# A change to a kernel

A Trainium2 kernel in Tile. Each change is traced through the code before it is run; then its result is given, and at the end why.

## The inputs

From the reference program:

~~~python
kernel_name = 'mk_seq_preln_d1_jaxref_r4_85541d'
_drawn_inputs = setup_inputs
def setup_inputs(seed: int=0):
    np.random.seed(seed)
    _w = jnp.asarray
    def _L0_attn_setup():
        import jax, jax.numpy as jnp
        import numpy as np
        B, T, D, H = (64, 128, 256, 256)
        key = jax.random.key(seed)
        k1, k2, k3 = jax.random.split(key, 3)
        scale = 0.02
        return {'x': jax.random.normal(k1, (B, T, D), dtype=jnp.float32), 'Wi': jax.random.normal(k2, (H, D), dtype=jnp.float32) * scale, 'bi': jnp.zeros((H,), dtype=jnp.float32), 'Wh': jax.random.normal(k3, (H, H), dtype=jnp.float32) * scale, 'bh': jnp.zeros((H,), dtype=jnp.float32)}
    _L0_attn_in = _L0_attn_setup()
    def _L0_ffn_setup():
        import jax, jax.numpy as jnp
        import numpy as np
        B, T, D = (4, 512, 256)
        H, DH, E, SEL = (8, 64, 5, 2)
        def _topk_mask(logits, k):
            _, idx = jax.lax.top_k(logits, k)
            return jnp.sum(jax.nn.one_hot(idx, logits.shape[-1], dtype=logits.dtype), axis=-2)
        key = jax.random.key(seed)
        ks = jax.random.split(key, 7)
        s = 0.02
        x = jax.random.normal(ks[0], (B, T, D), dtype=jnp.float32)
        Wq = jax.random.normal(ks[1], (D, H * DH), dtype=jnp.float32) * s
        Wk = jax.random.normal(ks[2], (D, H * DH), dtype=jnp.float32) * s
        Ws = jax.random.normal(ks[3], (D, H * E), dtype=jnp.float32) * s
        Wd = jax.random.normal(ks[4], (D, H * E), dtype=jnp.float32) * s
        Wv = jax.random.normal(ks[5], (E, D, DH), dtype=jnp.float32) * s
        Wo = jax.random.normal(ks[6], (E, DH, D), dtype=jnp.float32) * s
        return {'x': x, 'Wq': Wq, 'Wk': Wk, 'Ws': Ws, 'Wd': Wd, 'Wv': Wv, 'Wo': Wo}
    _L0_ffn_in = _L0_ffn_setup()
    _d = {'L0_attn_x': _L0_attn_in['x'], 'L0_attn_Wi': _L0_attn_in['Wi'], 'L0_attn_bi': _L0_attn_in['bi'], 'L0_attn_Wh': _L0_attn_in['Wh'], 'L0_attn_bh': _L0_attn_in['bh'], 'L0_ffn_Wq': _L0_ffn_in['Wq'], 'L0_ffn_Wk': _L0_ffn_in['Wk'], 'L0_ffn_Ws': _L0_ffn_in['Ws'], 'L0_ffn_Wd': _L0_ffn_in['Wd'], 'L0_ffn_Wv': _L0_ffn_in['Wv'], 'L0_ffn_Wo': _L0_ffn_in['Wo']}
    _x0 = _d['L0_attn_x']
    _d['L0_attn_x'] = jax.random.normal(jax.random.fold_in(jax.random.key(seed), 1), (2, 2048, 256), dtype=_x0.dtype)
    del _x0
    return _d
def setup_inputs(seed=0):
    import zlib
    import numpy as np
    out = dict(_drawn_inputs(seed))
    spreads = {'L0_attn_bi': (0.0, 0.1), 'L0_attn_bh': (0.0, 0.1)}
    factors = {'L0_ffn_Wq': 8.0,
     'L0_ffn_Wk': 8.0,
     'L0_ffn_Ws': 7.448,
     'L0_ffn_Wd': 5.795,
     'L0_ffn_Wv': 2.752,
     'L0_ffn_Wo': 2.773}
    for name, (base, spread) in spreads.items():
        noise = np.random.default_rng([zlib.crc32(name.encode()), seed]).standard_normal(out[name].shape)
        drawn = base * np.exp(spread * noise) if base else spread * noise
        out[name] = jnp.asarray(drawn.astype(out[name].dtype))
    for name, factor in factors.items():
        out[name] = (out[name] * factor).astype(out[name].dtype)
    return out
~~~

## The kernel

This version passes the check below. Parts that the changes do not touch are left out, as marked.

~~~python
from contextlib import ExitStack
import concourse.bass as bass
import concourse.tile as tile
from concourse import mybir
from concourse.masks import make_identity
from concourse._compat import with_exitstack
F32 = mybir.dt.float32
I32 = mybir.dt.int32
AF = mybir.ActivationFunctionType
ALU = mybir.AluOpType
AX = mybir.AxisListType
P = 128
EPS = 1e-5
PSUM = bass.MemoryType.PSUM
@with_exitstack
def rnn_then_switchhead_kernel(
# ... lines 17 to 28 left out
    Wo: bass.AP,
    out: bass.AP,
):
    nc = tc.nc
    B, T, D = x.shape
    E, _, DH = Wv.shape
    H = Wq.shape[1] // DH
    KC = D // P
    NCH = T // P
    NP = H // 2
    QB = 512
    NQ = T // QB
    QS = QB // P
    ED = E * DH
    HE = H * E
    SCALE = float(DH) ** -0.5
    const = ctx.enter_context(tc.tile_pool(name="const", bufs=1))
    keep = ctx.enter_context(tc.tile_pool(name="keep", bufs=1))
    rw = ctx.enter_context(ExitStack())
    rconst = rw.enter_context(tc.tile_pool(name="rconst", bufs=1))
    xt = []
    for c in range(NCH):
        t = rconst.tile([P, B, D], F32, tag=f"x{c}", name=f"x{c}")
# ... lines 52 to 58 stand in the diff
            out=xt[c], in_=x.rearrange("b (n s) d -> s n b d", s=NCH)[c]
        )
    load_x(0)
    wi = rconst.tile([P, KC, D], F32, name="wi")
    wh = rconst.tile([P, KC, D], F32, name="wh")
    bias = rconst.tile([P, 2, KC], F32, name="bias")
    bsum = rconst.tile([P, KC], F32, name="bsum")
    nc.scalar.dma_start(out=wi, in_=WiT.rearrange("(c p) h -> p c h", p=P))
    nc.scalar.dma_start(out=wh, in_=WhT.rearrange("(c p) h -> p c h", p=P))
    with nc.allow_non_contiguous_dma(reason="two columns of biases"):
        nc.scalar.dma_start(out=bias[:, 0, :], in_=bi.rearrange("(c p) -> p c", p=P))
        nc.scalar.dma_start(out=bias[:, 1, :], in_=bh.rearrange("(c p) -> p c", p=P))
    ident = const.tile([P, P], F32, name="ident")
# ... lines 72 to 94 stand in the diff
    nc.vector.memset(unit, 1.0)
    den_low = const.tile([P, B * H * NQ], F32, name="den_low")
    xT_of = [keep.tile([P, KC, T], F32, name=f"xT{b}") for b in range(B)]
    gates_of = [keep.tile([P, NCH, 2 * HE], F32, name=f"gates{b}") for b in range(B)]
    gl_of = {}
    def new_logits(b, k):
        gl_of[b, k] = keep.tile([P, NCH // 2, 2 * HE], F32, tag=f"gl{k}", name=f"gl{b}_{k}")
    def stats(dst, src):
        nc.vector.bn_stats(dst[0], src)
        nc.vector.bn_aggr(dst[1], dst[0])
    def roots(pool, var, n, nm):
        got = {}
        def begin():
            v = pool.tile([P, n], F32, tag="rt_v", name=f"v{nm}")
            nc.vector.tensor_scalar(v, var, EPS, None, ALU.add)
            half = pool.tile([P, n], I32, tag="rt_i", name=f"i{nm}")
            nc.vector.tensor_scalar(half, v.bitcast(I32), 1, None, ALU.logical_shift_right)
            y = pool.tile([P, n], I32, tag="rt_y", name=f"y{nm}")
            nc.vector.tensor_scalar(y, half, -1.0, float(0x5F3759DF), ALU.mult, ALU.add)
            got["v"], got["y"] = v, y.bitcast(F32)
        def better(k):
            v, y = got["v"], got["y"]
            a = pool.tile([P, n], F32, tag="rt_a", name=f"a{nm}_{k}")
# ... lines 118 to 135 left out
    HN = NCH // 2
# ... lines 137 to 139 left out
    def choose(pool, scratch, b, c0, nm):
        G = 8 * 2 * H
        got = {}
        def pair(d):
            if d == 1:
                got[0] = pool.tile([P, G, E], F32, tag="rank", bufs=1, name=f"rank{nm}")
            rank = got[0]
            if d == 1:
                nc.scalar.copy(rank, base.unsqueeze(1).to_broadcast([P, G, E]))
            g = gl_of[b, c0 // HN].rearrange("p c (g e) -> p (c g) e", e=E)
            w = E - d
            above = scratch([P, G, w], f"ge{nm}_{d}")
            nc.vector.tensor_tensor(above, g[:, :, 0:w], g[:, :, d:], ALU.is_ge)
            nc.vector.tensor_tensor(rank[:, :, d:], rank[:, :, d:], above, ALU.add)
            nc.vector.tensor_tensor(rank[:, :, 0:w], rank[:, :, 0:w], above, ALU.subtract)
        def settle():
            sg = scratch([P, 8, HE], f"sg{nm}")
            nc.scalar.activation(sg, gl_of[b, c0 // HN][:, :, 0:HE], AF.Sigmoid)
            gt = gates_of[b][:, c0 : c0 + 8, :]
            nc.vector.tensor_scalar(
                gt.rearrange("p c (g e) -> p (c g) e", e=E), got[0], 1.5, None, ALU.is_lt
            )
            nc.vector.tensor_tensor(gt[:, :, 0:HE], gt[:, :, 0:HE], sg, ALU.mult)
        return [lambda d=d: pair(d) for d in range(1, E)] + [settle]
    TOL = 4 * 2.0**-23
    S0 = 2
    apart = const.tile([P, 1], F32, name="apart")
    IN = [(0, 2), (2, 2), (4, 4), (8, 4), (12, 4)]
    OUT = [(0, 8), (8, 4), (12, 4)]
    with tc.tile_pool(name="prep", bufs=2) as pp, tc.tile_pool(
        name="lna", bufs=2
    ) as lnp, tc.tile_pool(name="step", bufs=2) as sp, tc.tile_pool(
        name="ps_f", bufs=2, space=PSUM
    ) as ps_f, tc.tile_pool(name="ps_h", bufs=1, space=PSUM) as ps_h, tc.manual_schedule():
# ... lines 174 to 183 left out
                st = lnp.tile([P, 6], F32, tag="st", name=f"sta{c}_{b}")
# ... lines 185 to 191 left out
            nb = lnp.tile([P, n * B], F32, tag="nb", name=f"nba{g}")
# ... lines 193 to 197 left out
            xn = pp.tile([P, B, D], F32, tag="xn", bufs=3, name=f"xn{c}")
# ... lines 199 to 220 left out
            tp = ps_f.tile([P, KC, B, P], F32, tag="tp", name=f"tpa{c}")
# ... lines 222 to 286 left out
        mv2 = lnp.tile([P, NCH, 2], F32, tag="mv2", bufs=1, name="mv2")
        root_of = {}
        def residual(c):
            tp = ps_f.tile([P, B, KC, P], F32, tag="tp", name=f"tpb{c}")
# ... lines 291 to 297 left out
            st = lnp.tile([P, 6], F32, tag="st2", name=f"stb{c}")
            stats((st, mv2[:, c, :]), xt[c][:, 0, :])
            g = group_out[c]
            c0, n = OUT[g]
# ... lines 302 to 307 left out
            nb = lnp.tile([P, n], F32, tag="nb2", name=f"nbb{g}")
            offset(nb, m[:, :, 0], got["y"])
            root_of[g] = (got["y"], nb)
        def norm(c):
            g = group_out[c]
            r, nb = root_of[g]
            k = c - OUT[g][0]
            xn = pp.tile([P, D], F32, tag="xn2", bufs=4, name=f"xn2_{c}")
# ... lines 316 to 324 left out
        def turn(c):
            xn = made.pop(("n", c))
            tp = ps_f.tile([P, KC, P], F32, tag="px", name=f"tpc{c}")
# ... lines 328 to 330 left out
        def logits(c):
            if c % HN == 0:
                new_logits(0, c // HN)
            pg = ps_h.tile([P, 2 * HE], F32, tag="pg", name=f"pg{c}")
# ... lines 335 to 343 left out
        def compare():
# ... lines 345 to 347 left out
            good = sp.tile([P, KC, B, NS], F32, tag="good", bufs=1, name="good")
            nc.vector.tensor_scalar(good, off, TOL, None, ALU.is_le)
            nc.vector.scalar_tensor_tensor(good, off, -TOL, good, ALU.is_ge, ALU.mult)
            count = sp.tile([P, 1], F32, tag="count", bufs=1, name="count")
            nc.vector.tensor_reduce(
                count, good.rearrange("p c b n -> p (c b n)"), AX.X, ALU.add
            )
            nc.vector.tensor_scalar(apart, count, float(N) - 0.5, None, ALU.is_lt)
        jobs = {}
        for c in range(NCH):
            k = 9 + c // 2 if c < 8 else max(OUT[group_out[c]][0] + OUT[group_out[c]][1] + 1, 9 + c // 2)
            k += (c % 2) if c >= 12 else 0
            jobs.setdefault(k, []).append((norm, c))
            jobs.setdefault(k + 1, []).append((turn, c))
            jobs.setdefault(k + 2, []).append((logits, c))
        for k in range(max(jobs) + 1):
            if k < S:
                step_b(k)
            if 1 <= k <= S:
                residual(k - 1)
            for f, c in jobs.get(k, []):
# ... lines 369 to 399 stand in the diff
            for g in range(4):
                o, d0 = g // 2, h * DH + g % 2 * R
                nc.tensor.matmul(
                    pk[g * R : (g + 1) * R],
                    lhsT=wk[:, kc, d0 : d0 + R],
                    rhs=xc[:, kc, c0 // 2 : (c0 + HC) // 2, o, :],
                    start=kc == 0,
                    stop=kc == KC - 1,
                    tile_position=(0, g * R),
                )
# ... lines 410 to 416 stand in the diff
                nc.tensor.matmul(
                    pq[g * R : (g + 1) * R, :],
                    lhsT=wq[:, kc, d0 : d0 + R],
                    rhs=xT_of[b][:, kc, n * QB : (n + 1) * QB],
                    start=kc == 0,
                    stop=kc == KC - 1,
                    tile_position=(0, g * R),
                )
        q = ap.tile([P, QB], F32, tag="q", name=f"q{i}_{part}")
        qs = ap.tile([P, QB], F32, tag="qs", name=f"qs{i}_{part}")
        nc.scalar.mul(q, pq, -SCALE)
        nc.sync.dma_start(out=qs[0:DH, :], in_=q[DH:P, :])
# ... lines 429 to 465 stand in the diff
        pr = xq_of.pop(("p", i, part))
        nc.vector.tensor_reduce(v_of[i][:, 4 * part : 4 * part + 4, :], pr, AX.X, ALU.add)
# ... lines 468 to 474 stand in the diff
                nc.tensor.matmul(
                    ss[g * R : (g + 1) * R, o, :],
                    lhsT=k_of[i][half, c, g * R : (g + 1) * R],
                    rhs=q_of[i, n][o][half, :],
                    start=True,
                    stop=True,
                    tile_position=(o * DH, g * R),
                )
        return ss
    def stage(t, ss):
        u, c = t // HC, t % HC
        if c == 0:
            part_of[u] = ap.tile([P, HC], F32, tag="part", name=f"part{u}")
        p = ap.tile([P, 2, QB], F32, tag="p", bufs=RING, name=f"p{t}")
        nc.vector.tensor_scalar(
            p, ss, 1.0, None, ALU.mult, ALU.min, accum_out=part_of[u][:, c : c + 1]
        )
        ring[t] = p
        if c == HC - 1:
# ... lines 494 to 517 stand in the diff
        if c == 0:
            o_of[u] = ps_o.tile([P, QH], F32, tag="o", name=f"o{u}")
        for o in range(2):
            for g in range(2):
                nc.tensor.matmul(
                    o_of[u][g * DH : (g + 1) * DH, :],
                    lhsT=v_of[i][:, 2 * c + o, :],
                    rhs=ring[t][:, o, g * QH : (g + 1) * QH],
                    start=c == 0 and o == 0,
                    stop=c == HC - 1 and o == 1,
# ... lines 528 to 752 stand in the diff
    with tc.If(flag > 0):
        with tc.tile_pool(name="fr", bufs=1) as fr, tc.tile_pool(
            name="f2", bufs=2
        ) as f2, tc.tile_pool(name="ps_x", bufs=2, space=PSUM) as ps_x:
            def bank(shape, nm):
                return ps_x.tile(shape, F32, tag="x", name=nm)
            wia = fr.tile([P, KC, D], F32, name="wia")
            wha = fr.tile([P, KC, D], F32, name="wha")
            ba = fr.tile([P, 2, KC], F32, name="ba")
# ... lines 762 to 764 left out
            with nc.allow_non_contiguous_dma(reason="two columns of biases"):
                nc.sync.dma_start(out=ba[:, 0, :], in_=bi.rearrange("(c p) -> p c", p=P))
                nc.sync.dma_start(out=ba[:, 1, :], in_=bh.rearrange("(c p) -> p c", p=P))
            nc.vector.tensor_tensor(bs, ba[:, 0, :], ba[:, 1, :], ALU.add)
# ... lines 769 to 772 left out
            def rows_of(c, nm):
                xa = f2.tile([P, B, D], F32, tag="xa", name=f"xa{nm}{c}")
                nc.sync.dma_start(out=xa, in_=x.rearrange("b (n s) d -> s n b d", s=NCH)[c])
                return xa
            def normal(xa, nm):
                mv = f2.tile([P, B, 2], F32, tag="mva", name=f"mv{nm}")
                for b in range(B):
                    st = f2.tile([P, 6], F32, tag="sta", name=f"st{nm}_{b}")
# ... lines 781 to 784 left out
                xn = f2.tile([P, B, D], F32, tag="xna", name=f"xn{nm}")
# ... lines 786 to 795 left out
            for c in range(NCH):
                xn = normal(rows_of(c, "p"), f"fa{c}")
                tp = bank([P, KC, B, P], f"tpf{c}")
# ... lines 799 to 836 left out
            for k in range(2):
                for b in range(B):
                    new_logits(b, k)
                    for c in range(k * HN, (k + 1) * HN):
# ... lines 841 to 844 left out
                        tp = bank([P, KC, P], f"tpg{b}_{c}")
# ... lines 846 to 852 left out
                        st = f2.tile([P, 6], F32, tag="stb", name=f"stg{b}_{c}")
# ... lines 854 to 857 left out
                        xn = f2.tile([P, D], F32, tag="xnb", name=f"xng{b}_{c}")
                        nc.vector.tensor_scalar(
                            xn, xa, mv[:, 0, 0:1], got["y"], ALU.subtract, ALU.mult
                        )
                        tq = bank([P, KC, P], f"tph{b}_{c}")
                        for kc in range(KC):
                            nc.tensor.transpose(
                                tq[:, kc, :], xn[:, kc * P : (kc + 1) * P], ident
                            )
                        nc.vector.tensor_copy(xT_of[b][:, :, c * P : (c + 1) * P], tq)
                        pg = bank([P, 2 * HE], f"pgf{b}_{c}")
                        pv = bank([P, E, DH], f"pvf{b}_{c}")
                        for kc in range(KC):
                            nc.tensor.matmul(
                                pg,
                                lhsT=xT_of[b][:, kc, c * P : (c + 1) * P],
                                rhs=wsd[:, kc, :],
                                start=kc == 0,
                                stop=kc == KC - 1,
                            )
                        for kc in range(KC):
# ... lines 879 to 885 stand in the diff
                        nc.scalar.copy(gl_of[b, k][:, c % HN, :], pg)
                        xe = f2.tile([P, DH, E], F32, tag="xe", name=f"xe{b}_{c}")
                        nc.scalar.copy(xe, pv.rearrange("p e k -> p k e"))
                        nc.sync.dma_start(out=xvd[b, c // 4][:, c % 4], in_=xe)
                    for f in choose(f2, bank, b, k * HN, f"f{b}_{k}"):
                        f()
        with tc.tile_pool(name="rows", bufs=1) as rows, tc.tile_pool(
            name="row2", bufs=2
        ) as row2, tc.tile_pool(name="ps_a", bufs=1, space=PSUM) as ps_a, tc.tile_pool(
            name="ps_b", bufs=2, space=PSUM
        ) as ps_b:
            for b in range(B):
                nc.sync.dma_start(out=gd[:, :, b, :], in_=gates_of[b])
                ya = rows.tile([P, NCH, E, DH], F32, tag="ya", name=f"ya{b}")
                nc.vector.memset(ya, 0.0)
                with tc.For_i(0, H, 1) as h:
                    wqk = rows.tile([P, 2, KC, DH], F32, tag="wqk", name=f"wqk{b}")
                    gv = rows.tile([P, NCH, E], F32, tag="gv", name=f"gv{b}")
                    gm = rows.tile([P, NCH, E], F32, tag="gm", name=f"gm{b}")
                    for j, W in enumerate((Wq, Wk)):
# ... lines 906 to 925 left out
                    for j, f in enumerate((SCALE, 1.0)):
                        for n in range(NQ):
                            pj = ps_b.tile([DH, QB], F32, tag="pj", name=f"pj{b}_{j}_{n}")
# ... lines 929 to 937 left out
                    for c in range(NCH):
# ... lines 939 to 956 left out
                        for j in range(NCH):
                            pt = ps_b.tile([P, P], F32, tag="pj", name=f"pt{b}_{c}_{j}")
                            nc.tensor.transpose(pt, ea[:, j * P : (j + 1) * P], ident)
                            eT = row2.tile([P, P], F32, tag="eT", name=f"eT{b}_{c}_{j}")
                            nc.scalar.copy(eT, pt)
                            nc.tensor.matmul(
# ... lines 963 to 966 left out
                                stop=j == NCH - 1,
                            )
                        ra = row2.tile([P, 1], F32, tag="ra", name=f"ra{b}_{c}")
                        nc.vector.reciprocal(ra, da)
                        mra = row2.tile([P, E], F32, tag="mra", name=f"mra{b}_{c}")
                        nc.vector.tensor_scalar(mra, gm[:, c, :], ra, None, ALU.mult)
                        pra = row2.tile([P, E, DH], F32, tag="pra", name=f"pra{b}_{c}")
                        nc.vector.tensor_tensor(
                            pra,
                            oa.unsqueeze(1).to_broadcast([P, E, DH]),
                            mra.unsqueeze(2).to_broadcast([P, E, DH]),
                            ALU.mult,
# ... lines 979 to 1000 stand in the diff
def kernel(
    L0_attn_x,
    L0_attn_Wi,
    L0_attn_bi,
    L0_attn_Wh,
    L0_attn_bh,
    L0_ffn_Wq,
    L0_ffn_Wk,
# ... lines 1009 to 1012 left out
):
# ... lines 1014 to 1016 left out
    ins = {
        "x": L0_attn_x,
        "WiT": np.asarray(L0_attn_Wi).T,
        "bi": L0_attn_bi,
        "WhT": np.asarray(L0_attn_Wh).T,
# ... lines 1022 to 1042 left out
~~~

## The check

Each version is built for the chip and then run in the instruction-level simulator with its race detector on. The run must end, and the outputs must be finite and agree with the reference within bounds. A version can fail by a data race, a semaphore race, a deadlock, NaN or inf, wrong values, a read of memory that it has not written, or a refusal by the build. The simulator fills memory that was never written with NaN and refuses most reads of bytes that still belong to an earlier tile. Tile gives a tile its slot at its first write; tiles of one tag take their slots in the order in which the code first writes them, while other ready work may be reordered; a deadlock over slots is found when the kernel is built. The race detector takes semaphore waits and drains, with what follows from them, as order. Queue order serves between TensorE's matmuls and transposes, except in the row-tile case below; on another engine it does not order a compute instruction's write after an earlier compute instruction's read, whatever the distance. It also counts as data races, when nothing orders them, two engines on one PSUM bank and 32-partition quadrant, reads included; two matmuls from different row tiles of one tiling mode into one bank and quadrant; and two Pool instructions in which different Q7 cores both read or both write the same 16 partitions, the cores being counted from each operand's start partition. A wait on an engine's compute instruction covers its earlier compute instructions. Most reads of SBUF or PSUM bytes last written under another tensor's name are refused, padding included.

## Change 1, to the kernel above

~~~diff
--- before.py
+++ after.py
@@ -52,7 +52,7 @@
         xt.append(t)
     dram = ctx.enter_context(tc.tile_pool(name="dram", bufs=1, space=bass.MemoryType.DRAM))
     x1d = dram.tile([NCH, P, B, D], F32, name="x1d")
-    yd = dram.tile([B, T // 512, P, 4, E, DH], F32, name="yd")
+    yd = dram.tile([B, T // 512, P, 2, E, 2, DH], F32, name="yd")
     xvd = dram.tile([B, NCH // 4, P, 4, DH, E], F32, name="xvd")
     def load_x(c):
         nc.sync.dma_start(
@@ -72,23 +72,22 @@
     make_identity(nc, ident)
     for c in range(1, NCH):
         load_x(c)
-    wsd = const.tile([P, KC, 2 * HE], F32, name="wsd")
+    wvg = const.tile([P, KC, ED + 2 * HE], F32, name="wvg")
+    wsd = wvg[:, :, ED:]
     nc.scalar.dma_start(out=wsd[:, :, 0:HE], in_=Ws.rearrange("(c p) g -> p c g", p=P))
     nc.scalar.dma_start(out=wsd[:, :, HE:], in_=Wd.rearrange("(c p) g -> p c g", p=P))
     wq = const.tile([P, KC, H * DH], F32, name="wq")
     wk = const.tile([P, KC, H * DH], F32, name="wk")
-    wv = const.tile([P, KC, E, DH], F32, name="wv")
-    wo = const.tile([P, (ED + P - 1) // P, D], F32, name="wo")
+    wo = const.tile([P, E, D], F32, name="wo")
     nc.sync.dma_start(out=wq, in_=Wq.rearrange("(c p) h -> p c h", p=P))
     nc.sync.dma_start(out=wk, in_=Wk.rearrange("(c p) h -> p c h", p=P))
     for kc in range(KC):
         nc.sync.dma_start(
-            out=wv[:, kc], in_=Wv[:, kc * P : (kc + 1) * P, :].rearrange("e p k -> p e k")
+            out=wvg[:, kc, 0:ED].rearrange("p (e k) -> p e k", k=DH),
+            in_=Wv[:, kc * P : (kc + 1) * P, :].rearrange("e p k -> p e k"),
         )
-    wo_rows = Wo.rearrange("e k d -> (e k) d")
-    o_chunks = [(i, min(P, ED - i)) for i in range(0, ED, P)]
-    for i, (r0, n) in enumerate(o_chunks):
-        nc.sync.dma_start(out=wo[0:n, i, :], in_=wo_rows[r0 : r0 + n, :])
+    for g in range(2):
+        nc.sync.dma_start(out=wo[g * DH : (g + 1) * DH], in_=Wo.rearrange("e k d -> k e d"))
     ones32 = const.tile([P, 32], F32, name="ones32")
     nc.vector.memset(ones32, 1.0)
     unit = const.tile([P, 1], F32, name="unit")
@@ -369,31 +368,34 @@
                 f(c)
         compare()
     rw.close()
-    U_T = NCH // 4
-    LE = U_T + 1
-    LAG = U_T + 2
-    RING = 2 * (LAG + 1) + 1
+    RUN = 4
+    U_T = NCH // 2 // RUN
+    LAG = U_T
+    RING = RUN * (LAG + 1) + 2
     TINY = 2.0**-60
     att = ctx.enter_context(ExitStack())
     ap = att.enter_context(tc.tile_pool(name="attn", bufs=2))
-    ps_s = att.enter_context(tc.tile_pool(name="ps_s", bufs=2, space=PSUM))
-    ps_o = att.enter_context(tc.tile_pool(name="ps_o", bufs=2, space=PSUM))
-    ps_m = att.enter_context(tc.tile_pool(name="ps_m", bufs=2, space=PSUM))
+    ps_s = att.enter_context(tc.tile_pool(name="ps_s", bufs=3, space=PSUM))
+    ps_o = att.enter_context(tc.tile_pool(name="ps_o", bufs=1, space=PSUM))
+    ps_m = att.enter_context(tc.tile_pool(name="ps_m", bufs=1, space=PSUM))
     def misc(shape, nm):
         return ps_m.tile(shape, F32, tag="m", name=nm)
+    def wide(nm):
+        return ps_s.tile([P, 2, QB], F32, tag="s", name=nm)
     heads = [(b, h) for b in range(B) for h in range(H)]
     units = [(i, n) for i in range(len(heads)) for n in range(NQ)]
-    NT = len(units) * U_T
+    NU = len(units)
+    HC = NCH // 2
+    NT = NU * HC
     k_of, v_of, q_of, xq_of, y_of = {}, {}, {}, {}, {}
-    ring, part_of, low_of, o_of, es_of = {}, {}, {}, {}, {}
-    HC = NCH // 2
+    ring, part_of, low_of, o_of, es_of, pd_of = {}, {}, {}, {}, {}, {}
     R = 32
     QH = QB // 2
     def keys(i, part):
         b, h = heads[i]
         if part == 0:
             k_of[i] = ap.tile([P, HC, P], F32, tag="k", name=f"k{i}")
-        pk = misc([P, HC // 2, P], f"pk{i}_{part}")
+        pk = wide(f"pk{i}_{part}")[:, 0].rearrange("p (c n) -> p c n", n=P)
         c0 = part * HC
         xc = xT_of[b].rearrange("p k (c o n) -> p k c o n", o=2, n=P)
         for kc in range(KC):
@@ -410,7 +412,7 @@
         nc.scalar.copy(k_of[i][:, c0 // 2 : (c0 + HC) // 2, :], pk)
     def queries(i, part):
         b, h = heads[i]
-        pq = misc([P, QB], f"pq{i}_{part}")
+        pq = wide(f"pq{i}_{part}")[:, 0]
         for kc in range(KC):
             for g in range(4):
                 n, d0 = 2 * part + g // 2, h * DH + g % 2 * R
@@ -429,37 +431,56 @@
         nc.sync.dma_start(out=qs[DH:P, :], in_=q[0:DH, :])
         q_of[i, 2 * part] = (q, qs)
         q_of[i, 2 * part + 1] = (qs, q)
-    def experts(b, c):
-        if c % 4 == 0:
-            xq_of["x", b] = ap.tile([P, 4, DH, E], F32, tag="xw", bufs=1, name=f"xw{b}_{c}")
-        pv = misc([P, E, DH], f"pv{b}_{c}")
-        for kc in range(KC):
-            nc.tensor.matmul(
-                pv.rearrange("p e k -> p (e k)"),
-                lhsT=xT_of[b][:, kc, c * P : (c + 1) * P],
-                rhs=wv[:, kc].rearrange("p e k -> p (e k)"),
-                start=kc == 0,
-                stop=kc == KC - 1,
-            )
-        nc.scalar.copy(xq_of["x", b][:, c % 4], pv.rearrange("p e k -> p k e"))
-        if c % 4 == 3:
-            nc.sync.dma_start(out=xvd[b, c // 4], in_=xq_of["x", b])
+    def experts(b, j):
+        if j % 2 == 0:
+            xq_of["x", b] = ap.tile([P, 4, DH, E], F32, tag="xw", name=f"xw{b}_{j}")
+        xw = xq_of["x", b]
+        lo, hi = (0, ED) if b == 0 else (0, ED + 2 * HE)
+        pv = wide(f"pv{b}_{j}")
+        for o in range(2):
+            c = 2 * j + o
+            for kc in range(KC):
+                nc.tensor.matmul(
+                    pv[:, o, lo:hi],
+                    lhsT=xT_of[b][:, kc, c * P : (c + 1) * P],
+                    rhs=wvg[:, kc, lo:hi],
+                    start=kc == 0,
+                    stop=kc == KC - 1,
+                )
+        nc.scalar.copy(
+            xw[:, 2 * (j % 2) : 2 * (j % 2) + 2],
+            pv[:, :, 0:ED].rearrange("p o (e k) -> p o k e", k=DH),
+        )
+        if b > 0:
+            if 2 * j % HN == 0:
+                new_logits(b, 2 * j // HN)
+            c = 2 * j % HN
+            nc.scalar.copy(gl_of[b, 2 * j // HN][:, c : c + 2, :], pv[:, :, ED:hi])
+        if j % 2:
+            nc.sync.dma_start(out=xvd[b, j // 2], in_=xw)
+            if b == 0:
+                xq_of[0, j // 2] = xw
     def fetch(i, part):
         xq = ap.tile([P, 4, DH, E], F32, tag="xq", bufs=1, name=f"xq{i}_{part}")
         nc.sync.dma_start(out=xq, in_=xvd[heads[i][0], part])
         xq_of[i, part] = xq
+    def gate(i, part):
+        b, h = heads[i]
+        pw = misc([P, 4, E], f"pw{i}_{part}")
+        nc.scalar.copy(pw, gates_of[b][:, 4 * part : 4 * part + 4, h * E : (h + 1) * E])
+        xq_of["w", i, part] = pw
     def mix(i, part):
         b, h = heads[i]
         if part == 0:
             v_of[i] = ap.tile([P, NCH, DH], F32, tag="v", name=f"v{i}")
         w = gates_of[b][:, 4 * part : 4 * part + 4, h * E : (h + 1) * E]
-        pr = ap.tile([P, 4, DH, E], F32, tag="pr", bufs=1, name=f"pr{i}_{part}")
+        tag = "xq" if i == 0 and part % 2 else "pr"
+        pr = ap.tile([P, 4, DH, E], F32, tag=tag, bufs=1, name=f"pr{i}_{part}")
         xq = xq_of.pop((i, part))
         if i == 0:
             nc.gpsimd.tensor_tensor(pr, xq, w.unsqueeze(2).to_broadcast([P, 4, DH, E]), ALU.mult)
         else:
-            pw = misc([P, 4, E], f"pw{i}_{part}")
-            nc.scalar.copy(pw, w)
+            pw = xq_of.pop(("w", i, part))
             nc.vector.tensor_tensor(pr, xq, pw.unsqueeze(2).to_broadcast([P, 4, DH, E]), ALU.mult)
         xq_of["p", i, part] = pr
     def mix_sum(i, part):
@@ -468,7 +489,7 @@
     def scores(t):
         i, n = units[t // HC]
         c = t % HC
-        ss = ps_s.tile([P, 2, QB], F32, tag="s", name=f"s{t}")
+        ss = wide(f"s{t}")
         for g in range(4):
             for o in range(2):
                 half = slice(o * DH, (o + 1) * DH)
@@ -494,24 +515,27 @@
             one = ap.tile([P, 1], F32, tag="one", name=f"one{u}")
             nc.vector.tensor_reduce(one, part_of.pop(u), AX.X, ALU.min)
             part_of["one", u] = one
-    def turn_low(u):
+    def find_low(u):
         pl = misc([P, P], f"pl{u}")
         nc.tensor.transpose(pl, part_of.pop(("one", u)).to_broadcast([P, P]), ident)
-        part_of["pl", u] = pl
-    def spread_low(u):
         low_of[u] = ap.tile([P, 1], F32, tag="low", name=f"low{u}")
-        nc.vector.tensor_reduce(low_of[u], part_of.pop(("pl", u)), AX.X, ALU.min)
+        nc.vector.tensor_reduce(low_of[u], pl, AX.X, ALU.min)
     def exponential(t):
         nc.scalar.activation(ring[t], ring[t], AF.Exp, scale=-1.0, bias=low_of[t // HC])
     def add_up(t):
         u, c = t // HC, t % HC
-        if c == 0:
-            return
-        if c == 1:
-            es_of[u] = ap.tile([P, 2, QB], F32, tag="es", name=f"es{u}")
-        nc.gpsimd.tensor_tensor(
-            es_of[u], ring[t], ring[t - 1] if c == 1 else es_of[u], ALU.add
-        )
+        if c in (1, 6):
+            e = ap.tile([P, 2, QB], F32, tag=f"es{c}", bufs=2 if c == 1 else 1, name=f"es{u}_{c}")
+            nc.gpsimd.tensor_tensor(e, ring[t], ring[t - 1], ALU.add)
+            es_of[u, c] = e
+        elif c in (2, 3, 7):
+            e = es_of[u, 6 if c == 7 else 1]
+            nc.gpsimd.tensor_tensor(e, e, ring[t], ALU.add)
+        elif c == 4:
+            nc.gpsimd.dma_start(out=es_of[u, 1], in_=ring[t], accum_op=ALU.add)
+    def join(u):
+        e = es_of[u] = es_of.pop((u, 1))
+        nc.gpsimd.tensor_tensor(e, e, es_of.pop((u, 6)), ALU.add)
     def products(t):
         u, c = t // HC, t % HC
         i, _ = units[u]
@@ -528,225 +552,285 @@
                 )
         ring.pop(t)
     def take(u):
-        os = ap.tile([P, QH], F32, tag="os", bufs=1, name=f"os{u}")
+        os = ap.tile([P, QH], F32, tag="os", name=f"os{u}")
         nc.scalar.copy(os, o_of.pop(u))
         o_of["s", u] = os
-    def close(u):
-        i, n = units[u]
-        b, h = heads[i]
-        os, es = o_of.pop(("s", u)), es_of.pop(u)
-        pc = misc([P, QB], f"pc{u}")
-        po = pc[:, 0 : QS * DH].rearrange("p (s k) -> p s k", k=DH)
-        pd = pc[:, QS * DH : QS * (DH + R)]
-        pt = pc[:, QS * (DH + R) :]
-        pr = pt.rearrange("p (s r) -> p s r", r=R)[:, :, 0]
-        for s in range(QH // P):
-            nc.tensor.transpose(
-                pc[:, s * P : (s + 1) * P], os[:, s * P : (s + 1) * P], ident
-            )
-        eq = es.rearrange("p o (s g r) -> p o g s r", g=4, r=R)
+    def add_den(pd, src, begin, end):
+        eq = src.rearrange("p o (s g r) -> p o g s r", g=4, r=R)
         for o in range(2):
             for g in range(4):
                 nc.tensor.matmul(
                     pd[g * R : (g + 1) * R, :],
                     lhsT=ones32,
                     rhs=eq[:, o, g],
-                    start=o == 0,
-                    stop=o == 1,
+                    start=begin and o == 0,
+                    stop=end and o == 1,
                     tile_position=(0, g * R),
                 )
+    def turn_result(u):
+        os = o_of.pop(("s", u))
+        po = pd_of[u][0]
+        for s in range(QH // P):
+            nc.tensor.transpose(
+                po[:, s * P : (s + 1) * P], os[:, s * P : (s + 1) * P], ident
+            )
+    def den_place(u):
+        if u not in pd_of:
+            if u == NU - 1:
+                pc = misc([P, QB], f"pc{u}")
+                pd_of[u] = (pc[:, 0:QH], pc[:, QH : QH + P], pc[:, QH + P :])
+            else:
+                pc = wide(f"pc{u}")
+                pd_of[u] = (pc[:, 0, 0:QH], pc[:, 1, 0:P], pc[:, 1, P : 2 * P])
+        return pd_of[u][1]
+    def denominator(u):
+        add_den(den_place(u), es_of.pop(u), True, True)
+        turn_result(u)
+    def weigh(u):
+        i, n = units[u]
+        b, h = heads[i]
+        _, pd, pt = pd_of[u]
+        pr = pt.rearrange("p (s r) -> p s r", r=R)[:, :, 0]
         nc.vector.transpose(pt, pd)
         nc.vector.tensor_scalar(
             pr, pr, TINY, None, ALU.max, ALU.min, accum_out=den_low[:, u : u + 1]
         )
         nc.vector.reciprocal(pr, pr)
         mask = gates_of[b][:, n * QS : (n + 1) * QS, HE + h * E : HE + (h + 1) * E]
-        mr = ap.tile([P, QS, E], F32, tag="mr", name=f"mr{u}")
+        mr = ap.tile([P, 2, E, 2], F32, tag="mr", name=f"mr{u}")
         nc.vector.tensor_tensor(
-            mr.rearrange("p (s g) e -> p g s e", g=2),
-            mask.rearrange("p (g s) e -> p g s e", g=2),
-            pr.rearrange("p (g s) -> p g s", g=2).unsqueeze(3).to_broadcast([P, 2, QS // 2, E]),
+            mr,
+            mask.rearrange("p (g s) e -> p s e g", g=2),
+            pr.rearrange("p (g s) -> p s g", g=2).unsqueeze(2).to_broadcast([P, 2, E, 2]),
             ALU.mult,
         )
-        my = ap.tile([P, QS, E, DH], F32, tag="pro", name=f"pro{u}")
+        o_of["m", u] = mr
+    def masked(u, s0, s1):
+        w = s1 - s0
+        po = pd_of[u][0].rearrange("p (s g k) -> p s g k", g=2, k=DH)
+        if s0 == 0:
+            o_of["p", u] = ap.tile([P, 2, E, 2, DH], F32, tag="pro", name=f"pro{u}")
         nc.vector.tensor_tensor(
-            my,
-            po.unsqueeze(2).to_broadcast([P, QS, E, DH]),
-            mr.unsqueeze(3).to_broadcast([P, QS, E, DH]),
+            o_of["p", u][:, s0:s1],
+            po[:, s0:s1].unsqueeze(2).to_broadcast([P, w, E, 2, DH]),
+            o_of["m", u][:, s0:s1].unsqueeze(4).to_broadcast([P, w, E, 2, DH]),
             ALU.mult,
         )
-        o_of["p", u] = my
-    def recall(u):
-        b, n = heads[units[u][0]][0], units[u][1]
-        y_of[b, n] = ap.tile([P, QS, E, DH], F32, tag="y", name=f"y{b}_{n}")
-        nc.sync.dma_start(out=y_of[b, n], in_=yd[b, n])
+        if s1 == 2:
+            pd_of.pop(u)
     def gather(u):
         i, n = units[u]
         b, h = heads[i]
         my = o_of.pop(("p", u))
-        if h == H - 1:
-            nc.vector.tensor_tensor(y_of[b, n], y_of[b, n], my, ALU.add)
-        elif h == 0:
+        if h == 0:
             nc.sync.dma_start(out=yd[b, n], in_=my)
         else:
             nc.gpsimd.dma_start(out=yd[b, n], in_=my, accum_op=ALU.add)
+    def recall(u):
+        b, n = heads[units[u][0]][0], units[u][1]
+        if u == NU - 1:
+            y_of[b, n] = ap.tile([P, 2, E, 2, DH], F32, tag="xq", bufs=1, name=f"y{b}_{n}")
+        else:
+            y_of[b, n] = ap.tile([P, 2, E, 2, DH], F32, tag="xw", name=f"y{b}_{n}")
+        nc.sync.dma_start(out=y_of[b, n], in_=yd[b, n])
+    def join_last(u, s0, s1):
+        b, n = heads[units[u][0]][0], units[u][1]
+        y = y_of[b, n][:, s0:s1]
+        nc.vector.tensor_tensor(y, y, o_of["p", u][:, s0:s1], ALU.add)
     mv2 = ap.tile([P, NCH, 2], F32, tag="mv2", bufs=1, name="mv2b")
     later_of = {}
-    def x_fetch(c, nm):
-        xs = ap.tile([P, D], F32, tag="xs", name=f"xs{nm}{c}")
-        nc.sync.dma_start(out=xs, in_=x1d[c, :, 1, :])
-        later_of[nm, c] = xs
-    def x_stats(c):
-        st = ap.tile([P, 6], F32, tag="st2", name=f"st2_{c}")
-        stats((st, mv2[:, c, :]), later_of.pop(("m", c)))
+    def x_fetch(j, nm):
+        xs = ap.tile([P, 2, D], F32, tag="xs", name=f"xs{nm}{j}")
+        nc.sync.dma_start(
+            out=xs, in_=x1d[2 * j : 2 * j + 2, :, 1, :].rearrange("c p d -> p c d")
+        )
+        later_of[nm, j] = xs
+    def x_stats(j):
+        xs = later_of.pop(("m", j))
+        for o in range(2):
+            st = ap.tile([P, 6], F32, tag="st2", name=f"st2_{j}_{o}")
+            stats((st, mv2[:, 2 * j + o, :]), xs[:, o, :])
     root_got, root_ops = roots(ap, mv2[:, :, 1], NCH, "c")
     def x_offset():
         nb = ap.tile([P, NCH], F32, tag="nb2", bufs=1, name="nb2b")
         offset(nb, mv2[:, :, 0], root_got["y"])
         root_got["nb"] = nb
-    def x_norm(c):
-        xs = later_of.pop(("n", c))
-        xn = ap.tile([P, D], F32, tag="xn2", name=f"xn2b_{c}")
-        nc.scalar.activation(
-            xn,
-            xs,
-            AF.Identity,
-            scale=root_got["y"][:, c : c + 1],
-            bias=root_got["nb"][:, c : c + 1],
+    def x_norm(j):
+        xs = later_of.pop(("n", j))
+        xn = ap.tile([P, 2, D], F32, tag="xn2", bufs=1, name=f"xn2b_{j}")
+        for o in range(2):
+            c = 2 * j + o
+            nc.scalar.activation(
+                xn[:, o, :],
+                xs[:, o, :],
+                AF.Identity,
+                scale=root_got["y"][:, c : c + 1],
+                bias=root_got["nb"][:, c : c + 1],
+            )
+        later_of["x", j] = xn
+    def x_turn(j):
+        xn = later_of.pop(("x", j))
+        tp = wide(f"tpd{j}")[:, :, 0 : KC * P].rearrange("p o (k n) -> p o k n", n=P)
+        for o in range(2):
+            for kc in range(KC):
+                nc.tensor.transpose(tp[:, o, kc, :], xn[:, o, kc * P : (kc + 1) * P], ident)
+        nc.scalar.copy(
+            xT_of[1][:, :, 2 * j * P : (2 * j + 2) * P].rearrange("p k (o n) -> p o k n", n=P), tp
         )
-        later_of["x", c] = xn
-    def x_turn(c):
-        xn = later_of.pop(("x", c))
-        tp = misc([P, KC, P], f"tpd{c}")
-        for kc in range(KC):
-            nc.tensor.transpose(tp[:, kc, :], xn[:, kc * P : (kc + 1) * P], ident)
-        nc.scalar.copy(xT_of[1][:, :, c * P : (c + 1) * P], tp)
-    def x_logits(c):
-        if c % HN == 0:
-            new_logits(1, c // HN)
-        pg = misc([P, 2 * HE], f"pgb{c}")
-        for kc in range(KC):
-            nc.tensor.matmul(
-                pg,
-                lhsT=xT_of[1][:, kc, c * P : (c + 1) * P],
-                rhs=wsd[:, kc, :],
-                start=kc == 0,
-                stop=kc == KC - 1,
-            )
-        nc.scalar.copy(gl_of[1, c // HN][:, c % HN, :], pg)
-    yT_of = {}
-    def turn_out(b, c):
-        place = c % 2 * 2 + c % QS // 2
-        yf = y_of[b, c // QS][:, place].rearrange("p e k -> p (e k)")
-        py = misc([P, len(o_chunks), P], f"py{b}_{c}")
-        for k, (r0, m) in enumerate(o_chunks):
-            nc.tensor.transpose(py[0:m, k, :], yf[:, r0 : r0 + m], ident)
-        yT = ap.tile([P, len(o_chunks), P], F32, tag="yT", bufs=1, name=f"yT{b}_{c}")
-        full = sum(m == P for _, m in o_chunks)
-        nc.scalar.copy(yT[:, 0:full, :], py[:, 0:full, :])
-        for k, (r0, m) in enumerate(o_chunks):
-            if m < P:
-                nc.scalar.copy(yT[0:m, k, :], py[0:m, k, :])
-        z = ap.tile([P, D], F32, tag="z", name=f"z{b}_{c}")
-        nc.sync.dma_start(out=z, in_=x1d[c, :, b, :])
-        yT_of[b, c] = (yT, z)
-    def project_out(b, c):
-        yT, z = yT_of.pop((b, c))
-        pz = misc([P, D], f"pz{b}_{c}")
-        for k, (r0, m) in enumerate(o_chunks):
-            nc.tensor.matmul(
-                pz,
-                lhsT=yT[0:m, k, :],
-                rhs=wo[0:m, k, :],
-                start=k == 0,
-                stop=k == len(o_chunks) - 1,
-            )
-        nc.vector.tensor_tensor(z, pz, z, ALU.add)
-        nc.sync.dma_start(out=out[b].rearrange("(n s) d -> s n d", s=NCH)[c], in_=z)
-    first, before, behind = {}, {}, {}
-    def at(table, T, f, *a):
-        table.setdefault(T, []).append(lambda: f(*a))
-    H_T = NQ * U_T
+    z_of, yT_of = {}, {}
+    def rows_out(x, b, n, j):
+        c0 = n * QS + j
+        return x[c0 : c0 + QS // 2 + 1 : QS // 2].rearrange("c p d -> p c d")
+    def turn_out(b, n, j):
+        y = y_of[b, n]
+        py = wide(f"py{b}_{n}_{j}").rearrange("p o (a n) -> p (o a) n", n=P)
+        for e in range(E):
+            nc.tensor.transpose(py[:, e, :], y[:, j, e].rearrange("p g k -> p (g k)"), ident)
+        yT = ap.tile([P, E, P], F32, tag="yT", name=f"yT{b}_{n}_{j}")
+        nc.scalar.copy(yT, py[:, 0:E, :])
+        yT_of[b, n, j] = yT
+    def fetch_out(b, n, j):
+        z = ap.tile([P, 2, D], F32, tag="z", name=f"z{b}_{n}_{j}")
+        nc.sync.dma_start(out=z, in_=rows_out(x1d[:, :, b, :], b, n, j))
+        z_of[b, n, j] = z
+    def project_out(b, n, j):
+        yT, z = yT_of.pop((b, n, j)), z_of.pop((b, n, j))
+        pz = wide(f"pz{b}_{n}_{j}")
+        for e in range(E):
+            for g in range(2):
+                half = slice(g * DH, (g + 1) * DH)
+                nc.tensor.matmul(
+                    pz[:, g, 0:D],
+                    lhsT=yT[half, e, :],
+                    rhs=wo[half, e, :],
+                    start=e == 0,
+                    stop=e == E - 1,
+                    tile_position=(g * DH, 0),
+                )
+        nc.vector.tensor_tensor(z, pz[:, :, 0:D], z, ALU.add)
+        nc.sync.dma_start(
+            out=rows_out(out[b].rearrange("(n s) d -> s n d", s=NCH), b, n, j), in_=z
+        )
+    head, one, two, vec = {}, {}, {}, {}
+    def at(table, W, f, *a):
+        table.setdefault(W, []).append(lambda: f(*a))
+    H_W = NQ * U_T
+    for j, f in enumerate(choose(ap, misc, 0, 0, "a0") + choose(ap, misc, 0, HN, "a1")):
+        at(vec, j // 5, f)
+        if j % 5 == 4:
+            for part in (j // 5 * 2, j // 5 * 2 + 1):
+                at(vec, j // 5, mix, 0, part)
+                at(one, j // 5 + 1, mix_sum, 0, part)
     for i, (b, h) in enumerate(heads):
-        T0 = i * H_T
+        W0 = i * H_W
         if i > 0:
-            at(before, T0 - 2 * U_T + 1, keys, i, 0)
-            at(before, T0 - 2 * U_T + 3, queries, i, 0)
-            at(before, T0 - U_T + 1, keys, i, 1)
-        at(before, T0 + 1, queries, i, 1)
-        if i == 0:
-            for c in range(NCH):
-                at(behind, c // 4, experts, 0, c)
-            for j, f in enumerate(choose(ap, misc, 0, 0, "a0") + choose(ap, misc, 0, HN, "a1")):
-                at(behind, j // 3, f)
+            at(one, W0 - 6, keys, i, 0)
+            at(one, W0 - 4, keys, i, 1)
+            at(one, W0 - 2, queries, i, 0)
+        at(one, W0, queries, i, 1)
         for part in range(4):
-            T = T0 + U_T * (part - 3) if i > 0 else T0 + part
-            D1 = i > 0
-            if i == 1:
-                T = (8, 10, 12, 16)[part]
-            at(behind, T - 1 if D1 else T + 2, fetch, i, part)
-            at(behind, T + 1 if D1 else T + 3, mix, i, part)
-            at(behind, T + 2 if D1 else T + 4, mix_sum, i, part)
-        if h == H - 3 and b + 1 < B:
-            for c in range(NCH):
-                at(behind, T0 + c, experts, b + 1, c)
-    for c in range(NCH):
-        at(behind, 8 + c, x_fetch, c, "m")
-        at(behind, 10 + c, x_stats, c)
-        at(behind, 30 + 2 * c, x_fetch, c, "n")
-        at(before, 32 + 2 * c, x_norm, c)
-        at(behind, 33 + 2 * c, x_turn, c)
-        at(behind, 34 + 2 * c, x_logits, c)
+            if i > 0:
+                W = max(3, W0 - 6 + 2 * part)
+                at(one if W == 3 else head, W - 1, fetch, i, part)
+                at(one, W, gate, i, part)
+                at(vec, W, mix, i, part)
+                at(vec, W, mix_sum, i, part)
+            else:
+                at(two, part // 2, experts, 0, 2 * part)
+                at(two, part // 2, experts, 0, 2 * part + 1)
+    for j in range(NCH // 2):
+        at(head, 4 + j, x_fetch, j, "m")
+        at(vec, 6 + j, x_stats, j)
+        at(head, 17 + 2 * j, x_fetch, j, "n")
+        at(one, 19 + 2 * j, x_norm, j)
+        at(two, 20 + 2 * j, x_turn, j)
+        at(two, 21 + 2 * j, experts, 1, j)
     for j, f in enumerate(root_ops + [x_offset]):
-        at(behind, 27 + j // 2, f)
+        at(vec, 15 + j // 2, f)
     for k in range(2):
         for j, f in enumerate(choose(ap, misc, 1, k * HN, f"b{k}")):
-            at(behind, 51 + 16 * k + j, f)
+            at(vec, 29 + 8 * k + j, f)
     for u, (i, n) in enumerate(units):
         b, h = heads[i]
-        T1 = (u + 1) * U_T
-        at(first, T1, turn_low, u)
-        at(before, T1, spread_low, u)
-        at(before, T1 + LAG, take, u)
-        at(before, T1 + LAG + 1, close, u)
-        at(behind, T1 + LAG + 2, gather, u)
-        if h == H - 1:
-            at(behind, T1 + LAG - 2, recall, u)
-            for s in range(QS):
-                at(behind, T1 + LAG + 3 + s, turn_out, b, n * QS + s)
-                at(before, T1 + LAG + 4 + s, project_out, b, n * QS + s)
+        W = U_T * u + LAG
+        if u == NU - 1:
+            continue
+        at(head, W, find_low, u)
+        at(head, W + 2, join, u)
+        at(one, W + 3, denominator, u)
+        at(vec, W + 3, weigh, u)
+        at(vec, W + 3, masked, u, 0, 2)
+        if h < H - 1:
+            at(one, W + 4, gather, u)
+        else:
+            at(head, W + 2, recall, u)
+            at(vec, W + 4, join_last, u, 0, 2)
+            for j in range(2):
+                at(head, W + 5 + j, fetch_out, b, n, j)
+                at(two, W + 5 + j, turn_out, b, n, j)
+                at(two, W + 6 + j, project_out, b, n, j)
+    def check():
+        worst = ap.tile([P, 1], F32, tag="one", name="worst")
+        nc.vector.tensor_reduce(worst, den_low, AX.X, ALU.min)
+        low = ap.tile([P, 1], F32, tag="low", name="low_den")
+        nc.vector.tensor_scalar(low, worst, TINY, None, ALU.is_le)
+        nc.vector.tensor_tensor(low, low, apart, ALU.add)
+        pf = ps_m.tile([1, 1], F32, tag="m", name="pf")
+        nc.tensor.matmul(pf, lhsT=low, rhs=unit, start=True, stop=True)
+        redo = ap.tile([1, 1], I32, tag="redo", name="redo")
+        nc.vector.tensor_scalar(redo, pf, 0.5, None, ALU.is_gt)
+        return redo
     with tc.manual_schedule():
         keys(0, 0)
         queries(0, 0)
         keys(0, 1)
-        for T in range(NT + LAG + U_T + 5):
-            new = [t for t in (2 * T, 2 * T + 1) if T < NT]
-            exp = [t for t in (2 * (T - LE), 2 * (T - LE) + 1) if 0 <= t < 2 * NT]
-            old = [t for t in (2 * (T - LAG), 2 * (T - LAG) + 1) if 0 <= t < 2 * NT]
-            for t in exp:
+        last = NU - 1
+        b, n = heads[units[last][0]][0], units[last][1]
+        NW = NT // RUN
+        for W in range(NW + LAG):
+            new = [t for t in range(RUN * W, RUN * (W + 1)) if t < NT]
+            old = [t for t in range(RUN * (W - LAG), RUN * (W - LAG + 1)) if t >= 0]
+            for f in head.pop(W, []):
+                f()
+            if W == NW:
+                recall(last)
+                find_low(last)
+            for t in old:
                 exponential(t)
-                add_up(t)
+                if t // HC < last:
+                    add_up(t)
             for t in new:
-                ss = scores(t)
-                stage(t, ss)
+                stage(t, scores(t))
+            for f in one.pop(W, []):
+                f()
             for t in old:
+                if t // HC == last:
+                    c = t % HC
+                    add_den(den_place(last), ring[t], c == 0, c == HC - 1)
                 products(t)
-            for f in first.pop(T, []):
+            if old and W % U_T:
+                take(old[0] // HC)
+            for f in two.pop(W, []):
                 f()
-            for f in before.pop(T, []):
+            for f in vec.pop(W, []):
                 f()
-            for f in behind.pop(T, []):
-                f()
-        assert not first and not before and not behind
-    worst = ap.tile([P, 1], F32, tag="one", name="worst")
-    nc.vector.tensor_reduce(worst, den_low, AX.X, ALU.min)
-    low = ap.tile([P, 1], F32, tag="low", name="low_den")
-    nc.vector.tensor_scalar(low, worst, TINY, None, ALU.is_le)
-    nc.vector.tensor_tensor(low, low, apart, ALU.add)
-    pf = ps_m.tile([1, 1], F32, tag="m", name="pf")
-    nc.tensor.matmul(pf, lhsT=low, rhs=unit, start=True, stop=True)
-    redo = ap.tile([1, 1], I32, tag="one", name="redo")
-    nc.vector.tensor_scalar(redo, pf, 0.5, None, ALU.is_gt)
+        weigh(last)
+        turn_result(last)
+        steps = [lambda j=j: (masked(last, j, j + 1), join_last(last, j, j + 1)) for j in range(2)]
+        W = NW + LAG
+        while head or one or two or vec:
+            for table in (head, one, two, vec):
+                for f in table.pop(W, []):
+                    f()
+            if steps:
+                steps.pop(0)()
+            W += 1
+        redo = check()
+        for j in range(2):
+            fetch_out(b, n, j)
+            turn_out(b, n, j)
+        for j in range(2):
+            project_out(b, n, j)
     flag = nc.values_load(redo[0:1, 0:1], min_val=0, max_val=1)
     att.close()
     gd = dram.tile([P, NCH, B, 2 * HE], F32, name="gd")
@@ -879,7 +963,7 @@
                             nc.tensor.matmul(
                                 pv.rearrange("p e k -> p (e k)"),
                                 lhsT=xT_of[b][:, kc, c * P : (c + 1) * P],
-                                rhs=wv[:, kc].rearrange("p e k -> p (e k)"),
+                                rhs=wvg[:, kc, 0:ED],
                                 start=kc == 0,
                                 stop=kc == KC - 1,
                             )
@@ -979,22 +1063,21 @@
                         )
                         nc.vector.tensor_tensor(ya[:, c], ya[:, c], pra, ALU.add)
                 for c in range(NCH):
-                    yf = ya[:, c].rearrange("p e k -> p (e k)")
-                    pya = ps_b.tile([P, len(o_chunks), P], F32, tag="pj", name=f"pya{b}_{c}")
-                    yTa = row2.tile([P, len(o_chunks), P], F32, tag="yTa", name=f"yTa{b}_{c}")
+                    yTa = row2.tile([DH, E, P], F32, tag="yTa", name=f"yTa{b}_{c}")
                     za = row2.tile([P, D], F32, tag="za", name=f"za{b}_{c}")
                     nc.sync.dma_start(out=za, in_=x1d[c, :, b, :])
-                    for k, (r0, m) in enumerate(o_chunks):
-                        nc.tensor.transpose(pya[0:m, k, :], yf[:, r0 : r0 + m], ident)
-                        nc.scalar.copy(yTa[0:m, k, :], pya[0:m, k, :])
+                    for e in range(E):
+                        pya = ps_b.tile([DH, P], F32, tag="pj", name=f"pya{b}_{c}_{e}")
+                        nc.tensor.transpose(pya, ya[:, c, e, :], ident)
+                        nc.scalar.copy(yTa[:, e, :], pya)
                     pza = ps_a.tile([P, D], F32, tag="oa", name=f"pza{b}_{c}")
-                    for k, (r0, m) in enumerate(o_chunks):
+                    for e in range(E):
                         nc.tensor.matmul(
                             pza,
-                            lhsT=yTa[0:m, k, :],
-                            rhs=wo[0:m, k, :],
-                            start=k == 0,
-                            stop=k == len(o_chunks) - 1,
+                            lhsT=yTa[:, e, :],
+                            rhs=wo[0:DH, e, :],
+                            start=e == 0,
+                            stop=e == E - 1,
                         )
                     nc.vector.tensor_tensor(za, pza, za, ALU.add)
                     nc.sync.dma_start(out=out[b].rearrange("(n s) d -> s n d", s=NCH)[c], in_=za)
~~~

### Trace

1. Diff by hunk, with B=2, T=2048, D=256, H=8, DH=64, E=5, NCH=16, KC=2, HE=40, ED=320.
 - `yd` becomes `[B,4,P,2,E,2,DH]`.
 - `wvg [P,2,400]` merges `wv` and `wsd`; `wo` becomes `[P,5,256]`, filled twice.
 - Constants: RUN=4, U_T=2, LAG=2, RING=14. PSUM pools become ps_s 3, ps_o 1, ps_m 1. `wide` is added; HC=8, NT=512, NW=128.
 - `keys`, `queries`, `scores` use `wide`. `experts` takes chunk pairs, and for b=1 also the logits. `gate` is split from `mix`; `pr` may take tag `xq`.
 - `add_den`, `weigh`, `masked` replace `close`; `find_low` replaces `turn_low` and `spread_low`; `add_up` is rewritten; `join` and `join_last` are added.
 - `x_fetch`, `x_stats`, `x_norm`, `x_turn` work on pairs; `turn_out` and `project_out` too.
 - Tables `head`, `one`, `two`, `vec`; the driver loop; the tail; `check`.
 - Fallback: `wvg[:, kc, 0:ED]`, and a per-expert output projection.

2. Weights. `wsd = wvg[:, :, ED:]` is 80 wide: Ws fills 0:40 and Wd 40:80. Wv fills 0:320 in (e k) order. For `wo`, g=0 fills partitions 0–63 and g=1 fills 64–127, so all bytes read later are written.

3. PSUM. `[P,2,512]` fp32 is 4096 bytes, two banks; 3×2+1+1 = 8 banks. `pv[:, o, 0:400]` is 1600 bytes in one bank. The Trainium skill's PSUM page limits one matmul output to one 2 KiB bank; each `o` has its own. In `experts` the groups for o=0 and o=1 therefore cannot clear each other's bits.

4. Start-up. W=0: `two` runs experts j=0..3, filling xw for parts 0 and 1; `vec` runs five choose pieces, then mix(0,0) with tag `pr` and mix(0,1) with tag `xq`. W=1: `one` sums both; experts 4..7 follow, then mixes 2 and 3. W=2: `one` sums parts 2 and 3 before the first `products`. v is complete before it is read.

5. Slot of `xq` (bufs=1). fetch(1,0) has W=max(3,2)=3 and sits in one[2], after mix_sum(0,3). fetch(1,1) has W=4 and sits in head[3], while mix(1,0), which reads the slot, is in vec[3]. Does this deadlock? The blocked instruction is a DMA on the sync queue. mix(1,0) needs gate(1,0) (ScalarE) and fetch(1,0), issued earlier. No printed sync DMA behind fetch(1,1) feeds mix(1,0): queries(1,0) comes at W=6. No engine cycle; the DMA waits and is then released.

6. Slot of `xw` in `recall` (bufs=2). recall(u+2) is in head[2u+8]; turn_out(u,1), the last reader of u's y, is in two[2u+8]. For u=28, W=64: the sync DMA waits on PE. PE at W=64 needs q(8,0), queued at W=62; queries(8,1)'s DMA behind the recall is first needed at W=68. Again no cycle.

7. Ring and accumulators. At W, tiles of W-2, W-1 and W are live: 12 of 14. es1(u) is written at 2u+2 and 2u+3, joined at head[2u+4], read at one[2u+5]; es1(u+2) starts at 2u+6. es6 is joined at 2u+4 before the next at 2u+5. Sums: c=1 takes 0 and 1; 2, 3, 4 (DMA accumulate) follow; c=6 takes 5 and 6; then 7. All eight are counted once. o_of is taken at odd W: W=3 takes unit 0 after tiles 4..7.

8. Output layout. os rows are g*64+k and its columns q%256. Transposing 128 columns gives po column s*128+g*64+k for chunk 2g+s. `weigh` views mask and pr as (g s) and makes mr in (s e g); `masked` matches in (s e g k). `rows_out` selects chunks n*4+j and n*4+j+2, which are g=0 and g=1 at s=j. `project_out` uses row tiles at 0 and 64 into `pz[:, 0]` and `pz[:, 1]`, separate banks, so the row-tile collision does not arise.

9. `masked` operand size. [2,5,2,64] has four free dims as written. The output is contiguous, po collapses to (s, e, 128), and mr to (20, 64). The Trainium skill names a three-3-D-pattern layout; whether the builder folds each operand is not shown, so this is a possible refusal only.

10. `x_turn`. The source is `wide(...)[:, :, 0 : KC * P].rearrange("p o (k n) -> p o k n", n=P)`, shape [128, o=2, k=2, 128], filled by `tp[:, o, kc, :]`. The destination is `xT_of[1][...].rearrange("p k (o n) -> p k o n", n=P)`, shape [128, k=2, o=2, 128]. Do the axes agree? The copy pairs axes by position: destination (k=a, o=b) receives source (o=a, k=b). Sizes are 2 and 2, so no shape mismatch stops it.

11. By hand, j=0: destination (0,0) gets chunk 0 features 0–127, right. Destination (k=0,o=1), chunk 1 features 0–127, gets tp(o=0,k=1), which is chunk 0 features 128–255. Destination (k=1,o=0) gets chunk 1 features 0–127. j=4 and j=7 do the same. Half of every chunk pair of batch 1 is exchanged.

12. Readers. `experts(1, j)` uses `xT_of[1]` for values and gating logits; `keys` and `queries` use it for heads 8–15. Contrast `experts`: source `p o k e` goes to xw's [o, k, e], which agrees. No printed main-path line rewrites `xT_of[1]` afterwards. The residual comes correctly from `x1d`, but the attention term for batch 1 is built from mixed tokens.

13. Could the fallback repair it? It reruns only when `redo` is set, from `den_low <= TINY` or `apart`. Swapped finite features still give row denominators far from 2^-60 in ordinary data, and `apart` concerns the recurrence only. It would not be triggered by this fault. The weight factors of 2.7 to 8 make the attention term non-negligible.

14. Tail. W=128: recall(63) in `xq`, free since W=120. W=130..133 drain unit 62's entries and run both `steps`, so y_of for the last unit is joined before its turn_out. No fault there.

15. Weighing. The slot waits of steps 5 and 6 have no cycle; the operand fold of step 9 is only possible. The transposed copy of step 10 is certain on every schedule, raises no shape error, and stays finite. The forecast is wrong values in batch 1.

Verdict before the run: it gives wrong values (chance of passing: 3 in 100).

### Result

The version passed the check. It also gave the right result on a Trainium2 chip.

## Why change 1 passed

A near version deadlocked:

~~~text
DeadlockException: Deadlock detected!
Tile z0_1_0_7953 (needed by I-7954, InstDMACopy from kernel.py::686) is waiting for a slot of tag 'z' of pool 'attn' (bufs=2); all of that tag's slots are held by z0_0_0_7752, z0_0_1_7853.
Tile s270_8340 (needed by I-8341, InstMatmult from kernel.py::496) is waiting for a slot of tag 's' of pool 'ps_s' (bufs=3); all of that tag's slots are held by pz0_1_0_8280, s268_8318, s269_8329.
If the tiles on a line above must be live at the same time, raise bufs= for their tag or give some of them another tag.
  line 1114, in kernel: with tile.TileContext(nc) as tc:
~~~

From that version to this one (the hunks that bear on the fault; 5 others are left out):

~~~diff
--- before.py
+++ after.py
@@ -759,5 +767,5 @@
             at(vec, W + 4, join_last, u, 0, 2)
             for j in range(2):
-                at(head, W + 4 + j, fetch_out, b, n, j)
+                at(head, W + 5 + j, fetch_out, b, n, j)
                 at(two, W + 5 + j, turn_out, b, n, j)
                 at(two, W + 6 + j, project_out, b, n, j)
@@ -809,9 +817,5 @@
         weigh(last)
         turn_result(last)
-        for j in range(2):
-            fetch_out(b, n, j)
-            masked(last, j, j + 1)
-            join_last(last, j, j + 1)
-        redo = check()
+        steps = [lambda j=j: (masked(last, j, j + 1), join_last(last, j, j + 1)) for j in range(2)]
         W = NW + LAG
         while head or one or two or vec:
@@ -819,6 +823,10 @@
                 for f in table.pop(W, []):
                     f()
+            if steps:
+                steps.pop(0)()
             W += 1
+        redo = check()
         for j in range(2):
+            fetch_out(b, n, j)
             turn_out(b, n, j)
         for j in range(2):
~~~

The place that could most easily break is tag `z` (two slots, the pool's default). A `z` slot is freed by the output DMA in `project_out`, which is on `nc.sync`, as is the load in `fetch_out`.

The message says that `z0_1_0` waits while `z0_0_0` and `z0_0_1` hold both slots. These are units 29 and 28, with W = 60 and 58. In the near version `at(head, W + 4 + j, fetch_out, b, n, j)` puts unit 29's first load in `head` 64. The store that frees `z0_0_0` is issued by `project_out` in `two` 64, later on the same queue. The blocked load therefore stands before the store that would release it. `pz0_1_0` then has no `z` to add, so its ps_s slot stays held. Likely VectorE, stuck on that add, also leaves `s268` and `s269` unread, hence `s270` waits.

With `W + 5 + j` that load moves to `head` 65, after the store of 64; the second moves to 66, after the store of 65. In the tail, `fetch_out` now follows the drain loop, whose last store for unit 62 is at 133; the earlier tail placement is not run alone. The ordering rule comes from the code and the message.

The trace in hindsight. Step 10 went wrong, and steps 11 to 13 and 15 rest on it. It quotes the destination as "p k (o n) -> p k o n" after cutting the slice to `[...]`. Source `tp` is `p o k n`, and the destination is likewise arranged to `p o k n` before the copy; the pass on simulator and chip agrees with that. The axis order was taken as k first without recopying the line whole, so the exchanged halves of step 11 do not exist. The second suspicion, step 9's operand fold, is in the passing version and was accepted.

No step visited tag `z`. Steps 5 and 6 did ask, for `xq` and `xw`, whether a blocked sync DMA stands before its own release, and closed soundly. The same question for `fetch_out` at `W + 5 + j` against the store in `project_out` at `W + 6 + j` of the unit two windows earlier would have named the real risk.

To carry over. When a load into a two-slot tag and the store that frees the slot share one DMA queue, check window by window that the store is issued before the load that needs its slot. Copy both access patterns in full before claiming that a copy exchanges axes.
